# Graph layer: layer norm, edge message sums and GRU node update

A Trainium2 kernel in Tile, and a series of changes to it. Each change is traced through the code, then its result is given.

A first phase normalises the rows of `x`, keeps relu(norm) transposed in `hT_all`, and writes its product with the first weight block to `A` in DRAM. The main loop then takes 391 pairs of edge groups, two units per pair. Pool gathers source rows into the `G` ring, from `x` for the first `RAW` pairs and from `A` afterwards, SP fetches edge features (`L`) and destinations (`Ld`), and Vector builds one-hot matrices with which the tensor engine sums messages per window of nodes. Every 14 pairs `node` runs a GRU update on a block of 512 nodes, and a flag selects a general path when the destinations do not fit the windows. `tc.manual_schedule()` keeps each engine's queue in the order of the code, and waits derived from tile accesses and slot releases order the engines against each other.

## The inputs

The reference program's inputs, by name, type and shape:

~~~text
x: float32 [12500, 128]
src: int32 [400000]
dst: int32 [400000]
edge_attr_32: float32 [400000, 32]
L0_gnn_w1: float32 [288, 128]
L0_gnn_b1: float32 [128]
L0_gnn_w2: float32 [128, 128]
L0_gnn_b2: float32 [128]
L0_gnn_w_ih: float32 [128, 384]
L0_gnn_b_ih: float32 [384]
L0_gnn_w_hh: float32 [128, 384]
L0_gnn_b_hh: float32 [384]
~~~

## The kernel

This version passes the check below.

~~~python
from contextlib import ExitStack
import concourse.bass as bass
import concourse.tile as tile
from concourse import mybir
from concourse._compat import with_exitstack
from concourse.masks import make_identity
F32 = mybir.dt.float32
F16 = mybir.dt.float16
I32 = mybir.dt.int32
U8 = mybir.dt.uint8
BF16 = mybir.dt.bfloat16
ET = mybir.EngineType
AF = mybir.ActivationFunctionType
ALU = mybir.AluOpType
AX = mybir.AxisListType
N, E, D, DE = 12500, 400000, 128, 32
T = E // 128
GRP = 4
PAIR = 2 * GRP
SUP0 = T % PAIR
NP = T // PAIR + 1
NU = 2 * NP
V = 32
SHIFT = 8
LAST = N - V - SHIFT
BP, BW = 14, 512
NB = -(-NP // BP)
DMIN = 320
QP = 2
W = 96
NT = -(-N // 128)
NFULL = N // 128
BAT = (4,) + (8,) * 11 + (NFULL - 92, 1)
RAW = 9
GBUFS = 9
PLACE = 20
CH = PLACE * PAIR
NR = 12672
@with_exitstack
def tile_gnn(ctx: ExitStack, tc: tile.TileContext, x, src, srcT, dstT, dstP, eaT, eaP, w1, b1, w2T, b2,
             wih, bih, whh, bhh, out):
    nc = tc.nc
    ctx.enter_context(tc.manual_schedule())
    const = ctx.enter_context(tc.tile_pool(name="const", bufs=1))
    hT_all = const.tile([128, N], F32, name="hT_all")
    gp = ctx.enter_context(tc.tile_pool(name="gp", bufs=GBUFS))
    p2 = ctx.enter_context(tc.tile_pool(name="p2", bufs=2))
    p3i = ctx.enter_context(tc.tile_pool(name="p3i", bufs=3))
    ps2 = ctx.enter_context(tc.tile_pool(name="ps2", bufs=2, space=bass.MemoryType.PSUM))
    ps1 = ctx.enter_context(tc.tile_pool(name="ps1", bufs=1, space=bass.MemoryType.PSUM))
    dram = ctx.enter_context(tc.tile_pool(name="dram", bufs=1, space=bass.MemoryType.DRAM))
    def tiles(k):
        return (0 if k == 0 else SUP0 + (k - 1) * PAIR, SUP0 + k * PAIR)
    def unit_tiles(u):
        k, h = divmod(u, 2)
        t0, t1 = tiles(k)
        return [(t0 + a * GRP + j, j, a) for j in (2 * h, 2 * h + 1) for a in range(2)
                if t0 + a * GRP + j < t1]
    src_i = {}
    def indices(c):
        if c * CH < T:
            n = min(CH, T - c * CH)
            src_i[c] = p3i.tile([128, CH], I32, name="src_i")
            nc.sync.dma_start(src_i[c][:, :n], srcT[:, c * CH:c * CH + n])
    indices(0)
    NPL = -(-NP // PLACE)
    dst_i = {}
    def dst_tile(c):
        if c >= NPL:
            return
        t0, t1 = tiles(c * PLACE)[0], tiles(min(NP, (c + 1) * PLACE) - 1)[1]
        dst_i[c] = p3i.tile([128, CH], I32, name="dst_i", bufs=2)
        nc.sync.dma_start(dst_i[c][:, :t1 - t0], dstT[:, t0:t1])
    ident = const.tile([128, 128], F32, name="ident")
    make_identity(nc, ident)
    iota = const.tile([128, V], F16, name="iota")
    nc.gpsimd.iota(iota, pattern=[[1, V]], base=0, channel_multiplier=0,
                   allow_small_or_imprecise_dtypes=True)
    A = dram.tile([N, D], F32, name="A")
    stats = dram.tile([N, 2], F32, name="stats")
    S = dram.tile([NR, D + 1], F32, name="S")
    G = {}
    def gather(k):
        if k >= NP:
            return
        G[k] = gp.tile([128, GRP, 2, D], F32, name="G")
        table = x if k < RAW else A
        for u in (2 * k, 2 * k + 1):
            for t, j, a in unit_tiles(u):
                c, i = divmod(t, CH)
                nc.gpsimd.indirect_dma_start(
                    out=G[k][:, j, a, :], out_offset=None, in_=table,
                    in_offset=bass.IndirectOffsetOnAxis(ap=src_i[c][:, i:i + 1], axis=0))
    for k in range(RAW):
        gather(k)
    RB = [const.tile([128, GRP, D + 4], F32, name=f"RB{i}") for i in range(3)]
    for r in RB:
        nc.vector.memset(r[:, :, D:], 1.0)
    OHB = [const.tile([128, GRP, 2, V], F32, name=f"OH{i}") for i in range(6)]
    nc.vector.memset(OHB[0], 0.0)
    w1a = const.tile([128, D], F32, name="w1a")
    nc.scalar.dma_start(w1a, w1[0:128, :])
    eps = const.tile([128, 1], F32, name="eps")
    nc.vector.memset(eps, 1e-5)
    ones = const.tile([1, 128], F32, name="ones")
    nc.vector.memset(ones, 1.0)
    brow = const.tile([33, 512], F32, name="brow")
    nc.vector.memset(brow, 0.0)
    zrow = const.tile([1, BW], BF16, name="zrow")
    nc.vector.memset(zrow, 0.0)
    RW = [const.tile([128, 2, D], F32, name=f"RW{i}") for i in range(4)]
    for r in RW:
        nc.vector.memset(r[0:96, :, :], 0.0)
        nc.vector.memset(r[96:128, :, :], 0.0)
    def bn(pool, xs, P, n):
        b = pool.tile([128, 8, 6], F32, name="bn")
        mv = pool.tile([128, 8, 2], F32, name="mv")
        for j in range(n):
            nc.vector.bn_stats(b[:P, j, :], xs(j))
        for j in range(n):
            nc.vector.bn_aggr(mv[:P, j, :], b[:P, j, :])
        return mv
    def bn_sqrt(pool, mv, P, n):
        s = pool.tile([128, 8], F32, name="s")
        nc.scalar.activation(s[:P, :n], mv[:P, :n, 1], AF.Sqrt, bias=eps[:P, :])
        return mv, s
    def bn_fin(pool, st, mvs, P, n):
        mv, s = mvs
        y = pool.tile([128, 8], F32, name="y")
        nc.vector.reciprocal(y[:P, :n], s[:P, :n])
        v = pool.tile([128, 8], F32, name="v")
        nc.vector.tensor_scalar(v[:P, :n], mv[:P, :n, 1], 1e-5, -0.5, op0=ALU.add, op1=ALU.mult)
        nc.vector.tensor_tensor(v[:P, :n], v[:P, :n], y[:P, :n], op=ALU.mult)
        nc.vector.tensor_tensor(v[:P, :n], v[:P, :n], y[:P, :n], op=ALU.mult)
        nc.vector.scalar_tensor_tensor(st[:P, :n, 0], v[:P, :n], 1.5, y[:P, :n],
                                       op0=ALU.add, op1=ALU.mult)
        nc.vector.scalar_tensor_tensor(st[:P, :n, 1], mv[:P, :n, 0], -1.0, st[:P, :n, 0],
                                       op0=ALU.mult, op1=ALU.mult)
    def relu_norm(o, xi, st):
        nc.scalar.activation(o, xi, AF.Relu, bias=st[:, 1:2], scale=st[:, 0:1])
    st_all = const.tile([128, NT, 2], F32, name="st_all")
    nc.vector.memset(st_all[:, NFULL, :], 0.0)
    with tc.tile_pool(name="pp", bufs=3) as pp:
        bats = [(sum(BAT[:b]), n) for b, n in enumerate(BAT)]
        xs = {}
        def PB(b):
            return 128 if bats[b][0] < NFULL else N - NFULL * 128
        def nodes(t, i0, n, P):
            return t[i0 * 128:i0 * 128 + n * P, :].rearrange("(p i) f -> p i f", p=P)
        def columns(b, c, e):
            i0, n = bats[b]
            t = hT_all[:, i0 * 128:i0 * 128 + n * PB(b)].rearrange("f (p i) -> f i p", i=n)
            return t[:, c:e, :]
        def load(b):
            if b < len(bats):
                i0, n = bats[b]
                P = PB(b)
                xs[b] = pp.tile([128, 8, D], F32, name="xs", bufs=5)
                nc.sync.dma_start(xs[b][:P, :n, :], nodes(x, i0, n, P))
        mvs, asb = {}, {}
        def stat(b):
            if b < len(bats):
                i0, n = bats[b]
                mvs[b] = bn(pp, lambda j: xs[b][:PB(b), j, :], PB(b), n)
        def sqr(b):
            if b < len(bats):
                mvs[b] = bn_sqrt(pp, mvs[b], PB(b), bats[b][1])
        def fin(b):
            if b < len(bats):
                i0, n = bats[b]
                bn_fin(pp, st_all[:, i0:i0 + n, :], mvs.pop(b), PB(b), n)
        for b in range(5):
            load(b)
        w1b = const.tile([128, D], F32, name="w1b")
        nc.sync.dma_start(w1b, w1[128:256, :])
        wih_s = const.tile([128, 3 * D], F32, name="wih_s")
        nc.sync.dma_start(wih_s, wih)
        whh_s = const.tile([128, 3 * D], F32, name="whh_s")
        nc.sync.dma_start(whh_s, whh)
        w2T_s = const.tile([128, D], F32, name="w2T_s")
        nc.sync.dma_start(w2T_s, w2T)
        b2_s = const.tile([128, 1], F32, name="b2_s")
        nc.sync.dma_start(b2_s, b2.rearrange("(f o) -> f o", o=1))
        rows = const.tile([1, 6 * D + D], F32, name="rows")
        nc.sync.dma_start(rows[:, 0:384], bih.rearrange("(o f) -> o f", o=1))
        nc.sync.dma_start(rows[:, 384:768], bhh.rearrange("(o f) -> o f", o=1))
        nc.sync.dma_start(rows[:, 768:896], b1.rearrange("(o f) -> o f", o=1))
        for r in RW:
            for a in range(2):
                nc.sync.dma_start(r[64 + 32 * a:96 + 32 * a, a, :], w1[256:288, :])
        indices(1)
        base_d = const.tile([1, NP - 1], I32, name="base_d")
        nc.sync.dma_start(base_d, dstT[0:1, SUP0::PAIR])
        dst_tile(0)
        stat(0)
        sqr(0)
        fin(0)
        stat(1)
        sqr(1)
        chunks = [(b, c) for b, (i0, n) in enumerate(bats) for c in range(0, n, 4)]
        def chunk(q):
            b, c = chunks[q]
            i0, n = bats[b]
            return b, i0, c, min(n, c + 4), PB(b), (i0 + c) * 128
        pts, pas = {}, {}
        NC = len(chunks)
        for q in range(NC + 3):
            if q < NC:
                b, i0, c, e, P, n0 = chunk(q)
                if c == 0:
                    stat(b + 2)
                    fin(b + 1)
            if 1 <= q <= NC:
                b, i0, c, e, P, n0 = chunk(q - 1)
                pts[q - 1] = ps2.tile([128, 512], F32, name="oh")
                for j in range(c, e):
                    nc.tensor.transpose(pts[q - 1][:, (j - c) * P:(j - c + 1) * P],
                                        xs[b][:P, j, :], ident[:P, :P])
                if e == bats[b][1]:
                    load(b + 5)
            if q >= 3:
                b, i0, c, e, P, n0 = chunk(q - 3)
                if c == 0:
                    asb[b] = pp.tile([128, 8, D], F32, name="asb", bufs=2)
                copy = nc.scalar.copy if q % 4 == 2 else nc.vector.tensor_copy
                copy(asb[b][:P, c:e, :], pas.pop(q - 3)[:P, :e - c, :])
            if q < NC:
                b, i0, c, e, P, n0 = chunk(q)
                for j in range(c, e):
                    relu_norm(xs[b][:P, j, :], xs[b][:P, j, :], st_all[:P, i0 + j, :])
                if e == bats[b][1]:
                    sqr(b + 2)
            if 1 <= q <= NC:
                b, i0, c, e, P, n0 = chunk(q - 1)
                copy = nc.scalar.copy if q % 4 == 0 else nc.vector.tensor_copy
                copy(columns(b, c, e), pts.pop(q - 1)[:, :(e - c) * P].rearrange(
                    "f (i p) -> f i p", i=e - c))
            if q >= 3:
                b, i0, c, e, P, n0 = chunk(q - 3)
                if e == bats[b][1]:
                    nc.sync.dma_start(nodes(A, i0, e, P), asb[b][:P, :e, :])
            if 2 <= q <= NC + 1:
                b, i0, c, e, P, n0 = chunk(q - 2)
                pas[q - 2] = ps2.tile([128, GRP, D], F32, name="pre")
                for j in range(c, e):
                    nc.tensor.matmul(pas[q - 2][:P, j - c, :], columns(b, j, j + 1)[:, 0, :],
                                     w1a, start=True, stop=True)
        for b0, b1, n in ((0, 1, BAT[0]), (1, 12, 8), (12, 13, BAT[12])):
            i0 = sum(BAT[:b0])
            for b in range(b0, b1):
                i = i0 + (b - b0) * n
                nc.sync.dma_start(
                    stats[i * 128:(i + n) * 128, :].rearrange("(p i) o -> p (i o)", i=n),
                    st_all[:, i:i + n, :].rearrange("p i o -> p (i o)"))
        nc.sync.dma_start(stats[NFULL * 128:N, :], st_all[:N - NFULL * 128, NFULL, :])
    p3 = ctx.enter_context(tc.tile_pool(name="p3", bufs=3, reuse_waits="tile"))
    TOT = p3.tile([128, 2 * BW - DMIN], F32, name="TOT", bufs=1)
    DEG = p3.tile([33, 2 * BW - DMIN], F32, name="DEG", bufs=1)
    nc.vector.memset(TOT, 0.0)
    nc.vector.memset(DEG, 0.0)
    nc.vector.memset(DEG[32:33, :BW], 1.0)
    dcol = p3.tile([128, NP + 128], F16, name="dcol", bufs=1)
    nc.vector.memset(dcol, 0.0)
    sums = p3.tile([2 * V, BP, D], F32, name="sums", bufs=1)
    base_f = const.tile([1, NP], F32, name="base_f")
    nc.vector.tensor_copy(base_f[:, 1:], base_d)
    nc.vector.memset(base_f[:, 0:1], 0.0)
    nc.vector.tensor_scalar(base_f, base_f, float(LAST), 0.0, op0=ALU.min, op1=ALU.max)
    base_b = p3.tile([128, NP, 2], F32, name="base_b", bufs=1)
    pm = ps1.tile([128, 512], F32, name="misc")
    nc.tensor.matmul(pm[:, :NP], ones, base_f, start=True, stop=True)
    nc.vector.tensor_copy(base_b[:, :, 0], pm[:, :NP])
    nc.vector.tensor_scalar(base_b[:, :, 1], pm[:, :NP], float(SHIFT), None, op0=ALU.add)
    place_c = const.tile([2 * V, 1], F32, name="place_c")
    nc.gpsimd.iota(place_c, pattern=[[0, 1]], base=0, channel_multiplier=1,
                   allow_small_or_imprecise_dtypes=True)
    node_of = p3.tile([2 * V, NP], F32, name="node_of", bufs=1)
    for a in range(2):
        s = slice(V * a, V * (a + 1))
        nc.vector.tensor_scalar(node_of[s, :], base_b[s, :, a], place_c[s, :], float(-V * a),
                                op0=ALU.add, op1=ALU.add)
    blk_f = const.tile([1, NB], F32, name="blk_f")
    nc.vector.tensor_scalar(blk_f, base_f[:, ::BP], float(N - BW), None, op0=ALU.min)
    blk_i = const.tile([1, NB], I32, name="blk_i")
    nc.vector.tensor_copy(blk_i, blk_f)
    off_f = const.tile([1, NB, 16], F32, name="off_f")
    off_i = const.tile([1, NB, 16], I32, name="off_i")
    base_i = const.tile([1, NB, 16], I32, name="base_i")
    step_f = const.tile([1, NB], F32, name="step_f")
    step_i = const.tile([1, NB], I32, name="step_i")
    nc.vector.memset(off_f, 0.0)
    for k0, k1, b0, b1_, n in ((0, (NB - 1) * BP, 0, NB - 1, BP),
                               ((NB - 1) * BP, NP, NB - 1, NB, NP - (NB - 1) * BP)):
        nc.vector.tensor_tensor(
            off_f[:, b0:b1_, :n], base_f[:, k0:k1].rearrange("o (b n) -> o b n", n=n),
            blk_f[:, b0:b1_, None].to_broadcast([1, b1_ - b0, n]), op=ALU.subtract)
        nc.vector.tensor_copy(base_i[:, b0:b1_, :n],
                              base_f[:, k0:k1].rearrange("o (b n) -> o b n", n=n))
    nc.vector.tensor_scalar(off_i, off_f, float(BW - V - SHIFT), 0.0, op0=ALU.min, op1=ALU.max)
    nc.vector.tensor_tensor(step_f[:, 1:], blk_f[:, 1:], blk_f[:, :-1], op=ALU.subtract)
    nc.vector.memset(step_f[:, 0:1], float(BW))
    step_c = const.tile([1, NB], F32, name="step_c")
    nc.vector.tensor_scalar(step_c, step_f, float(BW), float(DMIN), op0=ALU.min, op1=ALU.max)
    nc.vector.tensor_copy(step_i, step_c)
    nc.vector.tensor_tensor(step_f, step_f, step_c, op=ALU.not_equal)
    dloc = const.tile([128, T], F16, name="dloc")
    lim = const.tile([128, 2, NPL], F32, name="lim")
    def place(c):
        if c >= NPL:
            return
        k0, k1 = c * PLACE, min(NP, (c + 1) * PLACE)
        t0, t1 = tiles(k0)[0], tiles(k1 - 1)[1]
        df = p2.tile([128, CH], F32, name="dst_f")
        nc.vector.tensor_copy(df[:, :t1 - t0], dst_i.pop(c)[:, :t1 - t0])
        if k0 == 0:
            for a in range(2):
                e = min(SUP0, (a + 1) * GRP)
                nc.vector.tensor_scalar(dloc[:, a * GRP:e], df[:, a * GRP:e],
                                        float(-SHIFT * a), None, op0=ALU.add)
        kb = max(k0, 1)
        tb = tiles(kb)[0]
        nc.vector.tensor_tensor(
            dloc[:, tb:t1].rearrange("p (k t) -> p k t", t=GRP),
            df[:, tb - t0:t1 - t0].rearrange("p (k t) -> p k t", t=GRP),
            base_b[:, kb:k1, :].rearrange("p k a -> p (k a)")[:, :, None].to_broadcast(
                [128, 2 * (k1 - kb), GRP]), op=ALU.subtract)
        nc.vector.tensor_reduce(lim[:, 0, c:c + 1], dloc[:, t0:t1], AX.X, ALU.max)
        nc.vector.tensor_reduce(lim[:, 1, c:c + 1], dloc[:, t0:t1], AX.X, ALU.min)
    place(0)
    dst_tile(1)
    b1b = const.tile([128, D], F32, name="b1b")
    pm = ps1.tile([128, 512], F32, name="nd")
    nc.tensor.matmul(pm[:, :D], ones, rows[:, 768:896], start=True, stop=True)
    nc.vector.tensor_copy(b1b, pm[:, :D])
    w2ih = const.tile([128, 3 * D], F32, name="w2ih")
    def node_setup():
        pm = ps1.tile([128, 512], F32, name="nd")
        nc.tensor.matmul(pm[:, :384], w2T_s, wih_s, start=True, stop=True)
        nc.vector.tensor_copy(w2ih, pm[:, :384])
        pm = ps1.tile([128, 512], F32, name="misc")
        nc.tensor.matmul(pm[0:1, :384], b2_s, wih_s, start=True, stop=True)
        nc.vector.tensor_copy(brow[0:1, :384], pm[0:1, :384])
        nc.vector.tensor_tensor(rows[:, 0:256], rows[:, 0:256], rows[:, 384:640], op=ALU.add)
        nc.vector.tensor_copy(brow[32:33, 0:384], rows[:, 0:384])
        nc.vector.tensor_copy(brow[32:33, 384:512], rows[:, 640:768])
    spot = const.tile([2 * V, V + SHIFT], F32, name="spot")
    spot_h = const.tile([128, V + SHIFT], F16, name="spot_h")
    nc.vector.memset(spot, 0.0)
    nc.vector.memset(spot_h, 0.0)
    nc.vector.tensor_copy(spot[0:V, 0:V], ident[0:V, 0:V])
    nc.vector.tensor_copy(spot[V:2 * V, SHIFT:SHIFT + V], ident[V:2 * V, V:2 * V])
    nc.vector.tensor_copy(spot_h[:2 * V, :], spot)
    flag = const.tile([1, 1], I32, name="flag")
    def check_windows():
        m = const.tile([128, 2], F32, name="lim1")
        nc.vector.tensor_reduce(m[:, 0:1], lim[:, 0, :], AX.X, ALU.max)
        nc.vector.tensor_reduce(m[:, 1:2], lim[:, 1, :], AX.X, ALU.min)
        bad = const.tile([128, 2], F32, name="bad")
        nc.vector.tensor_scalar(bad[:, 0:1], m[:, 0:1], float(V - 1), None, op0=ALU.is_gt)
        nc.vector.tensor_scalar(bad[:, 1:2], m[:, 1:2], 0.0, None, op0=ALU.is_lt)
        one = const.tile([128, 1], F32, name="one")
        nc.vector.tensor_tensor(one, bad[:, 0:1], bad[:, 1:2], op=ALU.max)
        pm = ps2.tile([128, 512], F32, name="oh")
        nc.tensor.transpose(pm[0:1, :128], one, ident)
        f = const.tile([1, 8], F32, name="flags")
        nc.vector.tensor_reduce(f[:, 0:1], pm[0:1, :128], AX.X, ALU.max)
        nc.vector.tensor_reduce(f[:, 6:7], off_f, AX.XY, ALU.max)
        nc.vector.tensor_reduce(f[:, 7:8], off_f, AX.XY, ALU.min)
        nc.vector.tensor_scalar(f[:, 1:2], f[:, 6:7], float(BW - V - SHIFT), None, op0=ALU.is_gt)
        nc.vector.tensor_scalar(f[:, 5:6], f[:, 7:8], 0.0, None, op0=ALU.is_lt)
        nc.vector.tensor_reduce(f[:, 2:3], step_f, AX.X, ALU.max)
        nc.vector.tensor_scalar(f[:, 3:4], blk_f[:, NB - 1:NB], float(N - BW), None,
                                op0=ALU.not_equal)
        nc.vector.tensor_copy(f[:, 4:5], f[:, 5:6])
        nc.vector.tensor_reduce(f[:, 6:7], f[:, 0:6], AX.X, ALU.max)
        nc.vector.tensor_copy(flag, f[:, 6:7])
    Ls, Ds, OH, RT, HE, SEG = ({} for _ in range(6))
    def fetch(q):
        if q * QP >= NP:
            return
        n = min(QP, NP - q * QP)
        Ls[q] = p3.tile([128, QP * 512], F32, name="L")
        c = slice(q * QP * 512, (q * QP + n) * 512)
        nc.sync.dma_start(Ls[q][2 * V:, :n * 512], eaP[:, c])
    def fetch_d(q):
        if q * QP >= NP:
            return
        n = min(QP, NP - q * QP)
        c = slice(q * QP * 512, (q * QP + n) * 512)
        Ds[q] = p3.tile([2 * V, QP * 512], I32, name="Ld")
        for a in range(2):
            nc.sync.dma_start(Ds[q][V * a:V * (a + 1), :n * 512],
                              dstP[a:a + 1, c].to_broadcast([V, n * 512]))
    def onehot_T(k):
        if k >= NP:
            return
        c = slice((k % QP) * 512, (k % QP + 1) * 512)
        nc.vector.tensor_scalar(Ls[k // QP][:2 * V, c], Ds[k // QP][:, c], node_of[:, k:k + 1],
                                None, op0=ALU.is_equal)
    bases, PB_ = {}, {}
    def window(k):
        if k >= NP:
            return
        b = k // BP
        if k % BP == 0:
            n = min(BP, NP - k)
            _, vals = nc.values_load_multi_w_load_instructions(
                base_i[0:1, b, 0:n], engines=[ET.DVE], min_val=0, max_val=LAST,
                skip_runtime_bounds_check_because="clamped above")
            for i, v in enumerate(vals):
                bases[k + i] = v
        hw = p3.tile([128, 2, V], F32, name="hw", bufs=2)
        s = hT_all[:, bass.ds(bases.pop(k), V + SHIFT)]
        nc.vector.tensor_copy(hw, bass.AP(tensor=s.tensor, offset=s.offset,
                                          ap=[list(s.ap[0]), [SHIFT, 2], [1, V]]))
        PB_[k] = ps2.tile([128, 512], F32, name="oh")
        nc.tensor.matmul(PB_[k][:2 * V, :D], hw.rearrange("p a v -> p (a v)"), w1b,
                         start=True, stop=True)
    def window_rows(k):
        if k >= NP:
            return
        pm = PB_.pop(k)
        for a in range(2):
            s = slice(V * a, V * (a + 1))
            nc.vector.tensor_tensor(RW[k % 4][s, a, :], pm[s, :D], b1b[s, :], op=ALU.add)
    def onehot(k):
        if k >= NP:
            return
        t0, t1 = tiles(k)
        OH[k] = OHB[k % len(OHB)]
        for a in range(2) if k == 0 else (None,):
            if a is None:
                o, s = OH[k].rearrange("p j a v -> p a j v"), slice(t0, t1)
                d = dloc[:, s].rearrange("p (a j) -> p a j", a=2)[:, :, :, None]
                shape = [128, 2, GRP, V]
                i = iota[:, None, None, :]
            else:
                e = min(t1, (a + 1) * GRP)
                o, d = OH[k][:, :e - a * GRP, a, :], dloc[:, a * GRP:e, None]
                shape = [128, e - a * GRP, V]
                i = iota[:, None, :]
            nc.vector.tensor_tensor(o, d.to_broadcast(shape), i.to_broadcast(shape),
                                    op=ALU.is_equal)
    def unit(u):
        k, h = divmod(u, 2)
        return G[k][:, 2 * h:2 * h + 2, :, :].rearrange("p j a f -> p (j a) f")
    def slots(u):
        return [(j % 2) * 2 + a for _, j, a in unit_tiles(u)]
    def raw_h(u):
        if u < 2 * RAW:
            for i, s in enumerate(slots(u)):
                relu_norm(unit(u)[:, s, :], unit(u)[:, s, :], HE[u][:, i, :])
    def raw_stats(u):
        if u < 2 * RAW:
            l = slots(u)
            HE[u] = bn_sqrt(p2, bn(p2, lambda j: unit(u)[:, l[j], :], 128, len(l)), 128, len(l))
    def raw_fin(u):
        if u < 2 * RAW:
            n = len(slots(u))
            st = p2.tile([128, GRP, 2], F32, name="st_raw", bufs=4)
            bn_fin(p2, st[:, :n, :], HE[u], 128, n)
            HE[u] = st
    def raw_turn(u):
        if u < 2 * RAW:
            l = slots(u)
            pt = ps1.tile([128, 512], F32, name="misc")
            for i, s in enumerate(l):
                nc.tensor.transpose(pt[:, i * 128:(i + 1) * 128], unit(u)[:, s, :], ident)
            hT = p3.tile([128, 512], F32, name="hTe", bufs=2)
            nc.vector.tensor_copy(hT[:, :len(l) * 128], pt[:, :len(l) * 128])
            HE[u] = hT
    PP = {}
    def pre(u):
        if u >= NU:
            return
        k, h = divmod(u, 2)
        PP[u] = ps2.tile([128, GRP, D], F32, name="pre")
        for i in range(2):
            c0 = (k % QP) * 512 + (2 * h + i) * 128
            raw = u in HE
            nc.tensor.matmul(PP[u][:, 2 * i:2 * i + 2, :], Ls[k // QP][:, c0:c0 + 128], RW[k % 4],
                             start=True, stop=not raw)
            if raw:
                l = unit_tiles(u)
                for n, (t, j, a) in enumerate(l):
                    if j % 2 == i:
                        cols = HE[u][:, n * 128:(n + 1) * 128]
                        nc.tensor.matmul(PP[u][:, 2 * i + a, :], cols, w1a, start=False,
                                         stop=n + 1 == len(l) or l[n + 1][1] != j)
    def add(u):
        if u >= NU:
            return
        if u in HE:
            RT[u] = PP.pop(u)
            HE.pop(u, None)
        else:
            RT[u] = unit(u)
            nc.vector.tensor_tensor(RT[u], PP.pop(u), RT[u], op=ALU.add)
    def relu(u):
        if u >= NU:
            return
        o = RB[u % 3]
        nc.scalar.activation(o[:, :, :D], RT.pop(u), AF.Relu)
        if u % 2:
            G.pop(u // 2, None)
    def seg(u):
        k, h = divmod(u, 2)
        if h == 0:
            SEG[k] = ps2.tile([128, 512], F32, name="seg")
            nc.tensor.matmul(SEG[k][:2 * V, :D + 1], zrow[:, :2 * V], zrow[:, :D + 1],
                             start=True, stop=False)
        l = unit_tiles(u)
        rest = l if h else l + unit_tiles(u + 1)
        for i, (t, j, a) in enumerate(l):
            nc.tensor.matmul(SEG[k][V * a:V * (a + 1), :D + 1], OH[k][:, j, a, :],
                             RB[u % 3][:, (j % 2) * 2 + a, :D + 1], start=False,
                             stop=all(b != a for _, _, b in rest[i + 1:]))
    def take(k):
        if k < 0:
            return
        pm = SEG.pop(k)
        nc.vector.tensor_copy(sums[:, k % BP, :], pm[:2 * V, :D])
        nc.scalar.copy(dcol[:2 * V, NP - 1 - k:NP - k], pm[:2 * V, D:D + 1])
    def node(b):
        def carry(o, p, d):
            m = BW - DMIN
            nc.vector.tensor_tensor(o[:, 0:m], p[:, 0:m], o[:, bass.ds(d, m)] if b else
                                    o[:, BW:BW + m], op=ALU.add)
            nc.vector.tensor_copy(o[:, m:BW], p[:, m:BW])
        g0 = nc.sync.value_load(blk_i[0:1, b:b + 1], min_val=0, max_val=N - BW)
        xb = p3.tile([128, 4, D], F32, name="xb", bufs=1)
        nc.sync.dma_start(xb, x[bass.ds(g0, BW), :].rearrange("(p i) f -> p i f", i=4))
        n = min(BP, NP - b * BP)
        _, offs = nc.values_load_multi_w_load_instructions(
            off_i[0:1, b, 0:n], engines=[ET.PE], min_val=0, max_val=BW - V - SHIFT,
            skip_runtime_bounds_check_because="clamped above")
        pt = ps1.tile([128, 512], F32, name="nd")
        pd = ps1.tile([128, 512], F32, name="misc")
        nc.tensor.matmul(pt, zrow[:, :128], zrow, start=True, stop=False)
        for i in range(n):
            nc.tensor.matmul(pt[:, bass.ds(offs[i], V + SHIFT)], sums[:, i, :], spot,
                             start=False, stop=i == n - 1)
        nc.tensor.matmul(pd, zrow[:, :128], zrow, start=True, stop=False)
        for i in range(n):
            c = NP - 1 - (b * BP + i)
            nc.tensor.matmul(pd[:, bass.ds(offs[i], V + SHIFT)], dcol[:, c:c + 128], spot_h,
                             start=False, stop=i == n - 1)
        d = nc.vector.value_load(step_i[0:1, b:b + 1], min_val=DMIN, max_val=BW)
        yield 1
        carry(TOT, pt, d)
        carry(DEG[0:1, :], pd[0:1, :], d)
        yield 1
        g = nc.tensor.value_load(blk_i[0:1, b:b + 1], min_val=0, max_val=N - BW)
        hT = hT_all[:, bass.ds(g, BW)]
        def gate(name, i, with_h, with_s):
            c = slice(i * D, (i + 1) * D)
            ci = slice(2 * D, 3 * D) if i == 3 else c
            pg = ps1.tile([128, 512], F32, name=name)
            nc.tensor.matmul(pg, brow[:, c], DEG[:, :BW], start=True, stop=False)
            if with_h:
                nc.tensor.matmul(pg, whh_s[:, ci], hT, start=False, stop=not with_s)
            if with_s:
                nc.tensor.matmul(pg, w2ih[:, ci], TOT[:, :BW], start=False, stop=True)
            return pg
        def temp():
            return p3.tile([128, BW], F32, name="gt", bufs=3)
        pr = gate("nd", 0, True, True)
        yield 1
        r = temp()
        nc.scalar.activation(r, pr, AF.Sigmoid)
        ph = gate("misc", 3, True, False)
        yield 1
        t = temp()
        nc.vector.tensor_tensor(t, r, ph, op=ALU.mult)
        pi = gate("nd", 2, False, True)
        yield 1
        nc.vector.tensor_tensor(t, t, pi, op=ALU.add)
        pz = gate("misc", 1, True, True)
        yield 1
        nc.scalar.activation(t, t, AF.Tanh)
        z = temp()
        nc.scalar.activation(z, pz, AF.Sigmoid)
        yield 1
        gv = nc.vector.value_load(blk_i[0:1, b:b + 1], min_val=0, max_val=N - BW)
        q = r
        nc.vector.tensor_tensor(q, hT_all[:, bass.ds(gv, BW)], t, op=ALU.subtract)
        yield 1
        nc.vector.tensor_tensor(q, q, z, op=ALU.mult)
        yield 1
        nc.vector.tensor_tensor(q, q, t, op=ALU.add)
        yield 1
        po = ps1.tile([128, 512], F32, name="nd")
        for i in range(4):
            nc.tensor.transpose(po[:, i * D:(i + 1) * D], q[:, i::4], ident)
        yield 1
        nc.vector.tensor_tensor(xb, xb, po.rearrange("p (i f) -> p i f", i=4), op=ALU.add)
        yield 4
        nc.sync.dma_start(out[bass.ds(g0, BW), :].rearrange("(p i) f -> p i f", i=4), xb)
    def gates_mm(pn, S, dg, hT):
        nc.tensor.matmul(pn[:W, :], dg, brow, start=True, stop=False)
        nc.tensor.matmul(pn[:W, 0:256], hT, whh_s[:, 0:256], start=False, stop=False)
        nc.tensor.matmul(pn[:W, 384:512], hT, whh_s[:, 256:384], start=False, stop=False)
        nc.tensor.matmul(pn[:W, 0:384], S, w2ih, start=False, stop=True)
    def gates(pool, pn, xi, h):
        rz = pool.tile([W, 256], F32, name="rz")
        nc.scalar.activation(rz, pn[:W, 0:256], AF.Sigmoid)
        t = pool.tile([W, D], F32, name="t")
        nc.vector.tensor_tensor(t, rz[:, 0:128], pn[:W, 384:512], op=ALU.mult)
        nc.vector.tensor_tensor(t, t, pn[:W, 256:384], op=ALU.add)
        nn = pool.tile([W, D], F32, name="nn")
        nc.scalar.activation(nn, t, AF.Tanh)
        d = pool.tile([W, D], F32, name="d")
        nc.vector.tensor_tensor(d, h, nn, op=ALU.subtract)
        o = pool.tile([W, D], F32, name="o")
        nc.vector.tensor_tensor(o, xi, nn, op=ALU.add)
        nc.vector.tensor_tensor(d, d, rz[:, 128:256], op=ALU.mult)
        nc.vector.tensor_tensor(o, o, d, op=ALU.add)
        return o
    asked = [RAW]
    def gathers(u):
        while asked[0] < NP and 2 * (asked[0] - GBUFS) + 1 < u + 2:
            gather(asked[0])
            asked[0] += 1
    def run(it):
        for _ in it:
            pass
    gathers(0)
    for q in range(2):
        fetch_d(q)
        fetch(q)
    fetch_d(2)
    for k in range(3):
        window(k)
        window_rows(k)
    def stages(u):
        if u + 7 >= 0:
            raw_stats(u + 7)
        if u + 6 >= 0:
            raw_fin(u + 6)
            raw_h(u + 6)
        if u % 2 == 0:
            onehot_T(u // 2 + 3)
        elif u > -7:
            onehot(u // 2 + 3)
        if u + 4 >= 0:
            raw_turn(u + 4)
        if u + 3 >= 0:
            pre(u + 3)
        if u + 2 >= 0:
            add(u + 2)
            relu(u + 2)
    for u in range(-7, 0):
        stages(u)
    nodes_left = []
    def step(left):
        if left:
            q = left[0]
            if q[1] > 1:
                q[1] -= 1
            else:
                q[1] = next(q[0], None)
                if q[1] is None:
                    left.pop(0)
    for u in range(NU):
        k, h = divmod(u, 2)
        gathers(u)
        if h == 0:
            if k % QP == 0:
                fetch_d(k // QP + 3)
                fetch(k // QP + 2)
            if k % BP == 0 and k:
                nodes_left.append([node(k // BP - 1), 0])
            if k % PLACE == 1:
                indices(k // PLACE + 2)
            if k % PLACE == 5:
                place(k // PLACE + 1)
                dst_tile(k // PLACE + 2)
            if k == NP - 20:
                check_windows()
        def other(phase):
            if h == 0 and phase == 1:
                window(k + 3)
            if h == 0 and phase == 3:
                window_rows(k + 3)
            if phase == 3:
                step(nodes_left)
        other(0)
        if h == 0:
            take(k - 1)
        stages(u)
        other(1)
        other(2)
        seg(u)
        if u == 0:
            node_setup()
        other(3)
    take(NP - 1)
    nodes_left.append([node(NB - 1), 0])
    for it, _ in nodes_left:
        run(it)
    fb = ctx.enter_context(tc.tile_pool(name="fb", bufs=1, side="right"))
    def general_setup():
        z = fb.tile([128, 11 * (D + 1)], F32, name="z")
        nc.vector.memset(z, 0.0)
        Sv = S.rearrange("(p r) f -> p (r f)", p=128)
        for i in range(9):
            nc.sync.dma_start(Sv[:, i * 11 * (D + 1):(i + 1) * 11 * (D + 1)], z)
        low = fb.tile([128, 128], F32, name="low")
        nc.gpsimd.iota(low, pattern=[[-1, 128]], base=0, channel_multiplier=1,
                       allow_small_or_imprecise_dtypes=True)
        nc.vector.tensor_scalar(low, low, 0.0, None, op0=ALU.is_gt)
        spare = fb.tile([128, 1], F32, name="spare")
        nc.gpsimd.iota(spare, pattern=[[1, 1]], base=N, channel_multiplier=1,
                       allow_small_or_imprecise_dtypes=True)
        return low, spare
    def rows_of(o, table, idx):
        nc.gpsimd.indirect_dma_start(
            out=o, out_offset=None, in_=table,
            in_offset=bass.IndirectOffsetOnAxis(ap=idx[:, 0:1], axis=0))
    def general_edges(i, low, spare):
        isrc = fb.tile([128, 1], I32, name="isrc")
        nc.sync.dma_start(isrc, srcT[:, bass.ds(i, 1)])
        idst = fb.tile([128, 1], I32, name="idst")
        nc.sync.dma_start(idst, dstT[:, bass.ds(i, 1)])
        ea = fb.tile([128, 128], F32, name="ea")
        nc.sync.dma_start(ea[64:96, :], eaT[:, bass.ds(i * 128, 128)])
        ag = fb.tile([128, D], F32, name="ag")
        rows_of(ag, A, isrc)
        xd = fb.tile([128, D], F32, name="xd")
        rows_of(xd, x, idst)
        sd = fb.tile([128, 2], F32, name="sd")
        rows_of(sd, stats, idst)
        relu_norm(xd, xd, sd)
        pm = ps1.tile([128, 512], F32, name="misc")
        nc.tensor.transpose(pm[:, :D], xd, ident)
        hT = fb.tile([128, D], F32, name="hT")
        nc.vector.tensor_copy(hT, pm[:, :D])
        pn = ps1.tile([128, 512], F32, name="nd")
        nc.tensor.matmul(pn[:, :D], hT, w1b, start=True, stop=False)
        nc.tensor.matmul(pn[:, :D], ea[64:96, :], RW[0][64:96, 0, :], start=False, stop=True)
        R = fb.tile([128, D + 1], F32, name="R1")
        nc.vector.tensor_tensor(ag, ag, b1b, op=ALU.add)
        nc.vector.tensor_tensor(ag, ag, pn[:, :D], op=ALU.add)
        nc.scalar.activation(R[:, :D], ag, AF.Relu)
        nc.vector.memset(R[:, D:D + 1], 1.0)
        df = fb.tile([128, 1], F32, name="df")
        nc.vector.tensor_copy(df, idst)
        dw = fb.tile([128, 128], F32, name="dw")
        nc.vector.tensor_copy(dw, df.to_broadcast([128, 128]))
        pm = ps1.tile([128, 512], F32, name="misc")
        nc.tensor.transpose(pm[:, :128], dw, ident)
        M = fb.tile([128, 128], F32, name="M")
        nc.vector.tensor_tensor(M, pm[:, :128], dw, op=ALU.is_equal)
        pn = ps1.tile([128, 512], F32, name="nd")
        nc.tensor.matmul(pn[:, :D + 1], M, R, start=True, stop=True)
        nc.vector.tensor_tensor(M, M, low, op=ALU.mult)
        cnt = fb.tile([128, 1], F32, name="cnt")
        nc.vector.tensor_reduce(cnt, M, AX.X, ALU.max)
        mv = fb.tile([128, 1], F32, name="mv1")
        nc.vector.tensor_tensor(mv, spare, df, op=ALU.subtract)
        nc.vector.tensor_tensor(mv, mv, cnt, op=ALU.mult)
        nc.vector.tensor_tensor(mv, mv, df, op=ALU.add)
        ito = fb.tile([128, 1], I32, name="ito")
        nc.vector.tensor_copy(ito, mv)
        sg = fb.tile([128, D + 1], F32, name="sg")
        rows_of(sg, S, idst)
        nc.vector.tensor_tensor(sg, sg, pn[:, :D + 1], op=ALU.add)
        nc.gpsimd.indirect_dma_start(
            out=S, out_offset=bass.IndirectOffsetOnAxis(ap=ito[:, 0:1], axis=0),
            in_=sg, in_offset=None)
    def general_nodes(sl):
        xn = fb.tile([W, D], F32, name="xn")
        nc.sync.dma_start(xn, x[sl, :])
        sn = fb.tile([W, 2], F32, name="sn")
        nc.sync.dma_start(sn, stats[sl, :])
        Sn = fb.tile([W, D + 1], F32, name="Sn")
        nc.sync.dma_start(Sn, S[sl, :])
        h = fb.tile([W, D], F32, name="hn")
        relu_norm(h, xn, sn)
        pm = ps1.tile([128, 512], F32, name="misc")
        nc.tensor.transpose(pm[:, 0:W], h, ident[:W, :W])
        nc.tensor.transpose(pm[:, 128:128 + W], Sn[:, :D], ident[:W, :W])
        nc.tensor.transpose(pm[0:1, 256:256 + W], Sn[:, D:D + 1], ident[:W, :W])
        hT = fb.tile([128, W], F32, name="hnT")
        nc.vector.tensor_copy(hT, pm[:, 0:W])
        ST = fb.tile([128, W], F32, name="SnT")
        nc.vector.tensor_copy(ST, pm[:, 128:128 + W])
        nc.vector.tensor_copy(DEG[0:1, :W], pm[0:1, 256:256 + W])
        pn = ps1.tile([128, 512], F32, name="nd")
        gates_mm(pn, ST, DEG[:, :W], hT)
        o = gates(fb, pn, xn, h)
        nc.sync.dma_start(out[sl, :], o)
    f = nc.values_load(flag[0:1, 0:1], min_val=0, max_val=1)
    with tc.If(f == 1):
        consts = general_setup()
        with tc.For_i(0, T, 1) as i:
            general_edges(i, *consts)
        with tc.For_i(0, N // W, 1) as i:
            general_nodes(bass.ds(i * W, W))
        general_nodes(slice(N - W, N))
_OUTS = [((12500, 128), 'float32')]
def _pairs(ea):
    import numpy as _np
    first = _np.zeros((PAIR * 128, DE), ea.dtype)
    first[:SUP0 * 128] = ea[:SUP0 * 128]
    v = _np.concatenate([first, ea[SUP0 * 128:]]).reshape(NP, 2, GRP * 128, DE)
    return v.transpose(1, 3, 0, 2).reshape(2 * DE, NP * GRP * 128)
def _places(dst):
    import numpy as _np
    first = _np.full(PAIR * 128, -1, dst.dtype)
    first[:SUP0 * 128] = dst[:SUP0 * 128]
    v = _np.concatenate([first, dst[SUP0 * 128:]]).reshape(NP, 2, GRP * 128)
    return v.transpose(1, 0, 2).reshape(2, NP * GRP * 128)
def kernel(**inputs):
    import numpy as _np
    import concourse.bacc as _bacc
    import concourse.tile as _tile
    from concourse import mybir as _mybir
    from concourse.bass_utils import run_bass_kernel_spmd as _run
    a = {k: _np.asarray(v) for k, v in inputs.items()}
    ins = {
        "x": a["x"],
        "src": a["src"],
        "srcT": a["src"].reshape(T, 128).T,
        "dstT": a["dst"].reshape(T, 128).T,
        "dstP": _places(a["dst"]),
        "eaT": a["edge_attr_32"].T,
        "eaP": _pairs(a["edge_attr_32"]),
        "w1": a["L0_gnn_w1"],
        "b1": a["L0_gnn_b1"],
        "w2T": a["L0_gnn_w2"].T,
        "b2": a["L0_gnn_b2"],
        "wih": a["L0_gnn_w_ih"],
        "bih": a["L0_gnn_b_ih"],
        "whh": a["L0_gnn_w_hh"],
        "bhh": a["L0_gnn_b_hh"],
    }
    nc = _bacc.Bacc("TRN2", target_bir_lowering=False, num_devices=1)
    arrays, args = {}, []
    for name, v in ins.items():
        v = _np.ascontiguousarray(v)
        arrays[f"in_{name}"] = v
        args.append(nc.dram_tensor(f"in_{name}", v.shape, _mybir.dt.from_np(v.dtype),
                                   kind="ExternalInput").ap())
    for i, (shape, dtype) in enumerate(_OUTS):
        dt = _mybir.dt.from_np(_np.dtype(dtype))
        args.append(nc.dram_tensor(f"out_{i}", shape, dt, kind="ExternalOutput").ap())
    with _tile.TileContext(nc) as tc:
        tile_gnn(tc, *args)
    r = _run(nc, [arrays], core_ids=[0])
    return r.results[0]["out_0"]
~~~

## The check

Each version is built for the chip and then run in the instruction-level simulator with its race detector on. The run must end, and the outputs must be finite and agree with the reference within bounds. A version can fail by a data race (a PSUM bank conflict among them), a semaphore race, a deadlock, NaN or inf, wrong values, a read of memory that it has not written, or a refusal by the build. The simulator fills memory that was never written with NaN and refuses most reads of bytes that still belong to an earlier tile. Tile gives a tile its slot at its first write; tiles of one tag take their slots in the order in which the code first writes them, while other ready work may be reordered; a deadlock over slots is found when the kernel is built.

## Change 1, to the kernel above

~~~diff
--- before.py
+++ after.py
@@ -31,11 +31,15 @@
 NT = -(-N // 128)
 NFULL = N // 128
 BAT = (4,) + (8,) * 11 + (NFULL - 92, 1)
-RAW = 9
-GBUFS = 9
+RAW = 8
+GBUFS = 8
 PLACE = 20
 CH = PLACE * PAIR
+LOAD = 32
+STEP = 2
+SP_PAIRS = 7
 NR = 12672
+ROW = 512
 @with_exitstack
 def tile_gnn(ctx: ExitStack, tc: tile.TileContext, x, src, srcT, dstT, dstP, eaT, eaP, w1, b1, w2T, b2,
              wih, bih, whh, bhh, out):
@@ -56,6 +60,8 @@
         t0, t1 = tiles(k)
         return [(t0 + a * GRP + j, j, a) for j in (2 * h, 2 * h + 1) for a in range(2)
                 if t0 + a * GRP + j < t1]
+    JOBS0 = 14
+    by_hand = [JOBS0 + 5 + int((i + 1) * (NP - 15 - JOBS0) / SP_PAIRS) for i in range(SP_PAIRS)]
     src_i = {}
     def indices(c):
         if c * CH < T:
@@ -80,8 +86,13 @@
     stats = dram.tile([N, 2], F32, name="stats")
     S = dram.tile([NR, D + 1], F32, name="S")
     G = {}
+    taker, ring = {}, []
+    for k in range(NP):
+        if k not in by_hand:
+            taker[k] = ring[-GBUFS] if len(ring) >= GBUFS else -1
+            ring.append(k)
     def gather(k):
-        if k >= NP:
+        if k >= NP or k in by_hand:
             return
         G[k] = gp.tile([128, GRP, 2, D], F32, name="G")
         table = x if k < RAW else A
@@ -616,9 +627,48 @@
         nc.vector.tensor_tensor(d, d, rz[:, 128:256], op=ALU.mult)
         nc.vector.tensor_tensor(o, o, d, op=ALU.add)
         return o
+    late = ExitStack()
+    pj = late.enter_context(tc.tile_pool(name="pj", bufs=1, side="right"))
+    NJ = len(by_hand)
+    A_bytes = A.bitcast(U8).rearrange("n f -> (n f)")
+    at = const.tile([NJ, PAIR * 128], I32, name="at")
+    def job_indices(r):
+        t0 = tiles(by_hand[r])[0]
+        nc.sync.dma_start(at[r:r + 1, :], src[t0 * 128:(t0 + PAIR) * 128].rearrange(
+            "(o e) -> o e", o=1))
+    def one_by_one(r):
+        k = by_hand[r]
+        G[k] = pj.tile([128, GRP, 2, D], F32, name="G_sp")
+        rows = G[k].bitcast(U8)
+        for e0 in range(0, PAIR * 128, LOAD):
+            _, vals = nc.values_load_multi_w_load_instructions(
+                at[r:r + 1, e0:e0 + LOAD], engines=[ET.SP], min_val=0, max_val=ROW * (N - 1),
+                skip_runtime_bounds_check_because="src holds numbers of nodes")
+            for i, v in enumerate(vals):
+                e = e0 + i
+                a, j = divmod(e // 128, GRP)
+                nc.sync.dma_start(rows[e % 128:e % 128 + 1, j, a, :],
+                                  A_bytes[bass.ds(v, ROW)].rearrange("(o f) -> o f", o=1))
+                if i % STEP == STEP - 1:
+                    yield
+    PH = 4
+    live = []
+    def run_jobs(u, phase):
+        if phase == 0:
+            for r, k in enumerate(by_hand):
+                begin = 2 * by_hand[r - 1] + 2 if r else 2 * JOBS0
+                if u == begin:
+                    live[:] = [one_by_one(r), u, 2 * k - 8 - begin, 0]
+        if live:
+            it, begin, span, _ = live
+            want = -(-(PAIR * 128 // STEP) * ((u - begin) * PH + phase + 1) // (span * PH))
+            while live and live[3] < want:
+                live[3] += 1
+                if next(it, "end") == "end":
+                    live.clear()
     asked = [RAW]
     def gathers(u):
-        while asked[0] < NP and 2 * (asked[0] - GBUFS) + 1 < u + 2:
+        while asked[0] < NP and (asked[0] in by_hand or 2 * taker[asked[0]] + 1 < u + 2):
             gather(asked[0])
             asked[0] += 1
     def run(it):
@@ -677,7 +727,12 @@
                 dst_tile(k // PLACE + 2)
             if k == NP - 20:
                 check_windows()
+        for r in range(u, min(u + 1, NJ)):
+            job_indices(r)
+        if u == 2 * JOBS0 - 2:
+            nc.vector.tensor_scalar(at, at, float(ROW), None, op0=ALU.mult)
         def other(phase):
+            run_jobs(u, phase)
             if h == 0 and phase == 1:
                 window(k + 3)
             if h == 0 and phase == 3:
@@ -698,6 +753,7 @@
     nodes_left.append([node(NB - 1), 0])
     for it, _ in nodes_left:
         run(it)
+    late.close()
     fb = ctx.enter_context(tc.tile_pool(name="fb", bufs=1, side="right"))
     def general_setup():
         z = fb.tile([128, 11 * (D + 1)], F32, name="z")
~~~

The change shrinks the `G` ring to eight and has seven pairs loaded row by row on the SP queue into `G_sp`, from offsets in `at`. Two things are to be checked: whether every row of `G_sp` is written before its pair is read and only after the previous pair's last read, and whether `taker` names the true previous holder of each `G` slot.

`by_hand` evaluates to 70, 122, 174, 225, 277, 329 and 381. `at` is loaded at units 0 to 6, scaled on Vector at unit 26 and first read at unit 28. Its largest value is 12499 * 512 = 6399488, below the 2^24 up to which the Trainium skill's page "VectorE: DVE Perf Modes" calls integers exact. A job needs 512 calls of `next`, two copies each, and `want` reaches 512 in phase 3 of unit begin + span - 1 = 2k - 9. `add(2k)` reads `G_sp` in `stages(2k - 2)`, so all 1024 rows are issued before it. The next job begins at unit 2k + 2, behind the last read by `relu(2k + 1)` in `stages(2k - 1)`.

`ring` holds only gathered pairs, so `ring[-GBUFS]` is the eighth gathered pair before k: k - 8, or k - 9 across a hand-loaded pair. With eight slots and pairs finished in order, that is the oldest holder. From unit 0 on, `gather(k)` follows its final `relu`. `gather(8)`, asked for before unit -7, only waits on Pool, and the `iota` of `place_c` stands in front of it.

Verdict: it passes the check.

Result: the version passed the check.

## Change 2, to the kernel above

~~~diff
--- before.py
+++ after.py
@@ -31,11 +31,12 @@
 NT = -(-N // 128)
 NFULL = N // 128
 BAT = (4,) + (8,) * 11 + (NFULL - 92, 1)
-RAW = 9
+RAW = 10
 GBUFS = 9
 PLACE = 20
 CH = PLACE * PAIR
 NR = 12672
+HOLD = -2
 @with_exitstack
 def tile_gnn(ctx: ExitStack, tc: tile.TileContext, x, src, srcT, dstT, dstP, eaT, eaP, w1, b1, w2T, b2,
              wih, bih, whh, bhh, out):
~~~

The change raises `RAW` from 9 to 10, leaves `GBUFS` at 9, and adds a constant `HOLD` that nothing reads. Two things are to be checked: whether the last `G` of the opening gather loop can get a slot where its gather stands in the Pool queue, and whether the `iota` of `place_c` behind it can run before the Vector work that frees `G[0]`.

The opening loop `for k in range(RAW)` now calls `gather(0)` to `gather(9)`, and `gp` has nine slots. The first nine gathers take all nine, so the first indirect DMA of `gather(9)` needs `G[0]` back. `G[0]` is still to be read by `bn_stats` in `raw_stats(0)` and `raw_stats(1)`, normalised in place by `raw_h`, and read by the transposes of `raw_turn(1)`, all in `stages(-7)` to `stages(-3)`. `gather(9)` therefore stops the Pool queue.

Behind it on Pool stands `nc.gpsimd.iota(place_c, ...`. On Vector, the `tensor_scalar` that fills `node_of` reads `place_c[s, :]` and stands before `raw_stats(0)`. The Trainium skill's page "PSUM — Partial Sum Buffer" calls both queues strict FIFO.

The circle closes: `gather(9)` waits for the slot of `G[0]`, `G[0]` for `raw_stats(0)`, that for `node_of` ahead of it on Vector, `node_of` for `place_c`, and the `iota` for `gather(9)`. SP runs on to `fetch_d(3)` and stops too: its three `Ld` slots are freed by `onehot_T`, also behind `node_of`. `HOLD` plays no part.

Verdict: it deadlocks.

Result: the version deadlocked.

~~~text
DeadlockException: Deadlock detected!
Tile G_306 (needed by I-309, InstDMACopy from kernel.py::92) is waiting for a slot of tag 'G' (without tag= or offset=, a tile's tag is its name) of pool 'gp' (bufs=9); all of that tag's slots are held by G_106, G_131, G_156, G_181, G_206, G_231, G_256, G_281, G_90.
Tile Ld_1567 (needed by I-1568, InstDMACopy from kernel.py::393) is waiting for a slot of tag 'Ld' (without tag= or offset=, a tile's tag is its name) of pool 'p3' (bufs=3); all of that tag's slots are held by Ld_1302, Ld_1307, Ld_1312.
If the tiles on a line above must be live at the same time, raise bufs= for their tag or give some of them another tag.
  line 849, in kernel: with _tile.TileContext(nc) as tc:
~~~

## Change 3, to the kernel above

~~~diff
--- before.py
+++ after.py
@@ -31,7 +31,7 @@
 NT = -(-N // 128)
 NFULL = N // 128
 BAT = (4,) + (8,) * 11 + (NFULL - 92, 1)
-RAW = 9
+RAW = 10
 GBUFS = 9
 PLACE = 20
 CH = PLACE * PAIR
~~~

The change raises `RAW` from 9 to 10, so one more pair is gathered from `x` in the opening loop, with `GBUFS` still 9. Two things are to be checked: whether the release of `G[0]` is independent of everything queued behind `gather(9)` on the Pool engine, and whether `asked`, which starts at `RAW`, still keeps later gathers in step with slot releases.

`raw_stats(0)` is the first reader of `G[0]`, with `bn_stats` on Vector in `stages(-7)`; the last is `raw_turn(1)` in `stages(-3)`. In front of `raw_stats(0)` on Vector stands the loop that writes `node_of` from `place_c`. `place_c` is written by a `nc.gpsimd.iota`, which comes after the loop `for k in range(RAW)` and so behind `gather(9)` on Pool. The release of `G[0]` thus depends on an instruction queued behind `gather(9)`.

`asked` starts at 10, and 2 * (10 - 9) + 1 = 3 is below u + 2 from unit 2 on. Unit 3 had its `relu` in `stages(1)`, so that bound stays in step, but unit 2 is not reached.

Ten opening gathers meet nine slots: `gather(0)` to `gather(8)` hold them all, and `gather(9)` waits for `G[0]`. The `iota` waits behind `gather(9)`, `node_of` waits for the `iota`, `raw_stats(0)` waits behind `node_of`, and `G[0]` waits for `raw_stats(0)`. `fetch_d(3)` on SP then finds three `Ld` slots held as well, because `onehot_T` reads `node_of`. No member of the circle can move.

Verdict: it deadlocks.

Result: the version deadlocked.

~~~text
DeadlockException: Deadlock detected!
Tile G_306 (needed by I-309, InstDMACopy from kernel.py::91) is waiting for a slot of tag 'G' (without tag= or offset=, a tile's tag is its name) of pool 'gp' (bufs=9); all of that tag's slots are held by G_106, G_131, G_156, G_181, G_206, G_231, G_256, G_281, G_90.
Tile Ld_1567 (needed by I-1568, InstDMACopy from kernel.py::392) is waiting for a slot of tag 'Ld' (without tag= or offset=, a tile's tag is its name) of pool 'p3' (bufs=3); all of that tag's slots are held by Ld_1302, Ld_1307, Ld_1312.
If the tiles on a line above must be live at the same time, raise bufs= for their tag or give some of them another tag.
  line 848, in kernel: with _tile.TileContext(nc) as tc:
~~~

## Change 4, on top of change 1

~~~diff
--- before.py
+++ after.py
@@ -37,7 +37,7 @@
 CH = PLACE * PAIR
 LOAD = 32
 STEP = 2
-SP_PAIRS = 7
+SP_PAIRS = 8
 NR = 12672
 ROW = 512
 @with_exitstack
@@ -495,15 +495,15 @@
                 l = unit_tiles(u)
                 for n, (t, j, a) in enumerate(l):
                     if j % 2 == i:
-                        cols = HE[u][:, n * 128:(n + 1) * 128]
-                        nc.tensor.matmul(PP[u][:, 2 * i + a, :], cols, w1a, start=False,
+                        nc.tensor.matmul(PP[u][:, 2 * i + a, :],
+                                         HE[u][:, n * 128:(n + 1) * 128], w1a, start=False,
                                          stop=n + 1 == len(l) or l[n + 1][1] != j)
     def add(u):
         if u >= NU:
             return
         if u in HE:
             RT[u] = PP.pop(u)
-            HE.pop(u, None)
+            HE.pop(u)
         else:
             RT[u] = unit(u)
             nc.vector.tensor_tensor(RT[u], PP.pop(u), RT[u], op=ALU.add)
~~~

The change raises `SP_PAIRS` from 7 to 8, which respaces `by_hand` and shortens each job, and makes two equivalent edits around `HE`. Two things are to be checked: whether `run_jobs` issues all 1024 row copies of each `G_sp` within the shorter span before `add` reads it, and whether each job begins after the last read of the previous `G_sp`.

`by_hand` evaluates to 64, 109, 154, 200, 245, 290, 335 and 381. The first job spans 2 * 64 - 8 - 28 = 92 units; the others span twice their gap of 45 or 46, less 10, so 80 or 82. `want` scales with `span`: in phase 3 of unit begin + span - 1 its numerator is 512 * span * 4, which gives 512 calls. Each call issues two copies before its `yield`, so all 1024 stand by unit 2k - 9, and `add(2k)` reads in `stages(2k - 2)`. The eight rows of `at` arrive at units 0 to 7, before the scaling at unit 26.

A later job begins at unit 2 * `by_hand[r - 1]` + 2. For the previous pair k the final read, `relu(2k + 1)`, stands in `stages(2k - 1)`, three units earlier, so the one slot of `pj` has been read out. The previous iterator ended with call 513 at unit 2k - 8.

`ring` is rebuilt from the new list, and gaps of 45 or more put at most one hand-loaded pair between k and `taker[k]`. `HE.pop(u)` runs only under `if u in HE`, and the matmul takes the same slice.

Verdict: it passes the check.

Result: the version passed the check.

## Change 5, to the kernel above

~~~diff
--- before.py
+++ after.py
@@ -640,7 +640,6 @@
             raw_h(u + 6)
         if u % 2 == 0:
             onehot_T(u // 2 + 3)
-        elif u > -7:
             onehot(u // 2 + 3)
         if u + 4 >= 0:
             raw_turn(u + 4)
~~~

The change calls `onehot` in the even units, directly after `onehot_T`, where it was called in the odd units. Two things are to be checked: whether the buffer of `OHB` that `onehot` overwrites has had its last read by `seg` in program order, and whether `place` has written the columns of `dloc` that the earlier call reads.

`onehot(k)` now stands at unit 2k - 6, from k = 0 at unit -6 onward, so each k below 391 is still built once. It writes `OHB[k % len(OHB)]`, one of six buffers, last used by pair k - 6. The reads of that pair are the matmuls of `seg(2k - 12)` and `seg(2k - 11)`, issued in units 2k - 12 and 2k - 11. The overwrite stands five units behind the last of them, and the wait on those reads points only at work issued earlier. Pair k itself is read by `seg(2k)` at unit 2k, six units after the write.

`place(c)` fills `dloc` for pairs 20c to 20c + 19, cut off at pair 390. `place(0)` runs in the setup, before unit -7. For c from 1 the call comes at k = 20(c - 1) + 5, which is unit 40c - 30, and it precedes `stages(u)` there. The first `onehot` to read them, `onehot(20c)`, stands at unit 40c - 6, 24 units later. `place(19)`, the last, is at unit 730 against `onehot(380)` at unit 754. Writer and reader are both on Vector, and the tracked access to `dloc` supplies the wait.

Verdict: it passes the check.

Result: the version passed the check.

## Change 6, on top of change 1

~~~diff
--- before.py
+++ after.py
@@ -31,13 +31,13 @@
 NT = -(-N // 128)
 NFULL = N // 128
 BAT = (4,) + (8,) * 11 + (NFULL - 92, 1)
-RAW = 8
+RAW = 10
 GBUFS = 8
 PLACE = 20
 CH = PLACE * PAIR
 LOAD = 32
 STEP = 2
-SP_PAIRS = 7
+SP_PAIRS = 8
 NR = 12672
 ROW = 512
 @with_exitstack
~~~

The change raises `RAW` from 8 to 10 while `GBUFS` stays 8, and raises `SP_PAIRS` from 7 to 8. Two things are to be checked: whether `gather(8)` and `gather(9)` in the opening loop can get `G` slots without waiting on work queued behind them, and whether each respaced job completes its `G_sp` before the pair is read.

`GBUFS` is 8 and `range(RAW)` now runs to 9, with no number below 64 in `by_hand`. `gather(0)` to `gather(7)` take all eight slots of `G`. The first indirect DMA of `gather(8)` needs `G[0]` back, which is held until `raw_stats(0)`, `raw_stats(1)`, `raw_h` and `raw_turn(1)` have used it in `stages(-7)` to `stages(-3)`. Behind `gather(8)` and `gather(9)` on Pool stands the `iota` that writes `place_c`. Vector reads `place_c` for `node_of`, ahead of `raw_stats(0)`.

The jobs are in order: with eight of them the spans are 92, then 80 or 82 units, each issues its 1024 copies by unit 2k - 9, and `add(2k)` reads in `stages(2k - 2)`. The first job begins at unit 28, which is not reached.

The circle closes at `gather(8)`: it waits for `G[0]`, `G[0]` for `raw_stats(0)`, that for `node_of` in front of it on Vector, `node_of` for `place_c`, and the `iota` for `gather(8)`. `gather(9)` would need a second slot, but `gather(8)` is met first. On SP, `fetch_d(3)` also stops, its three `Ld` slots unread behind `node_of`.

Verdict: it deadlocks.

Result: the version deadlocked.

~~~text
DeadlockException: Deadlock detected!
Tile G_281 (needed by I-284, InstDMACopy from kernel.py::102) is waiting for a slot of tag 'G' (without tag= or offset=, a tile's tag is its name) of pool 'gp' (bufs=8); all of that tag's slots are held by G_106, G_131, G_156, G_181, G_206, G_231, G_256, G_90.
Tile Ld_1571 (needed by I-1572, InstDMACopy from kernel.py::403) is waiting for a slot of tag 'Ld' (without tag= or offset=, a tile's tag is its name) of pool 'p3' (bufs=3); all of that tag's slots are held by Ld_1306, Ld_1311, Ld_1316.
If the tiles on a line above must be live at the same time, raise bufs= for their tag or give some of them another tag.
  line 904, in kernel: with _tile.TileContext(nc) as tc:
~~~
